# Contiguous start-up input runs with a split first adjacency load, and a reordered last-chunk projection, normalisation and store

A Trainium2 kernel in raw Bass, reviewed for correctness before it was run.

## The reference

~~~python
import numpy as np
import jax
import jax.numpy as jnp
def _softmax(x, axis=-1):
    return jax.nn.softmax(x, axis=axis)
def _gelu(x):
    return jax.nn.gelu(x, approximate=True)
def _silu(x):
    return jax.nn.silu(x)
def _sigmoid(x):
    return jax.nn.sigmoid(x)
def _layernorm(x, axis=-1, eps=1e-05):
    m = jnp.mean(x, axis=axis, keepdims=True)
    v = jnp.var(x, axis=axis, keepdims=True)
    return (x - m) / jnp.sqrt(v + eps)
def _scatter_add(tgt, idx, src, axis=0):
    return tgt.at[idx].add(src)
def _segment_sum(src, seg, n):
    return jax.ops.segment_sum(src, seg, n)
kernel_name = 'mk_adj_resnorm_d1_adj_r2_261cc5'
def setup_inputs(seed: int=0):
    np.random.seed(seed)
    _w = jnp.asarray
    def _rec_inputs():
        import jax
        import jax.numpy as jnp
        _gk = jax.random.key(seed)
        x = -8.776e-05 + 1 * jax.random.normal(jax.random.fold_in(_gk, 1), (4096, 256), jnp.float32)
        _a = jax.random.bernoulli(jax.random.fold_in(_gk, 2), 0.000976562, (4096, 4096))
        _a = jnp.logical_or(_a, jnp.eye(4096, dtype=bool))
        _af = _a.astype(jnp.float32)
        _af = _af * jax.random.uniform(jax.random.fold_in(_gk, 3), (4096, 4096), jnp.float32, 0.05, 1)
        adj = _af
        return (x, adj)
    x, adj = _rec_inputs()
    def _L0_gnn_setup():
        import jax, jax.numpy as jnp
        import numpy as np
        N = 5000
        IN_F = 256
        OUT_F = 256
        key = jax.random.key(seed)
        k1, k2, k3 = jax.random.split(key, 3)
        x = jax.random.normal(k1, (N, IN_F), dtype=jnp.float32)
        adj = jax.random.uniform(k2, (N, N), dtype=jnp.float32)
        stdv = 1.0 / np.sqrt(OUT_F)
        weight = jax.random.uniform(k3, (IN_F, OUT_F), dtype=jnp.float32, minval=-stdv, maxval=stdv)
        t = jnp.ones((1,), dtype=jnp.float32)
        return {'x': x, 'adj': adj, 't': t, 'weight': weight}
    _L0_gnn_all = _L0_gnn_setup()
    _L0_gnn_in = {k: v for k, v in _L0_gnn_all.items() if k in ('t', 'weight')}
    del _L0_gnn_all
    return {'x': x, 'adj': adj, 'L0_gnn_t': _L0_gnn_in['t'], 'L0_gnn_weight': _L0_gnn_in['weight']}
def reference(x, adj, L0_gnn_t, L0_gnn_weight):
    import jax
    import jax.numpy as jnp
    def _L0_gnn_ref(x, adj, t, weight):
        import jax, jax.numpy as jnp
        import numpy as np
        N = 5000
        IN_F = 256
        OUT_F = 256
        ts = t[0]
        support = x @ weight
        return (1.0 - ts) * support + ts * (adj @ support)
    x = _layernorm(x + _L0_gnn_ref(x, adj, L0_gnn_t, L0_gnn_weight), axis=-1)
    return x
_drawn_inputs = setup_inputs
def setup_inputs(seed=0):
    import zlib
    import numpy as np
    out = dict(_drawn_inputs(seed))
    spreads = {}
    factors = {}
    for name, (base, spread) in spreads.items():
        noise = np.random.default_rng([zlib.crc32(name.encode()), seed]).standard_normal(out[name].shape)
        drawn = base * np.exp(spread * noise) if base else spread * noise
        out[name] = jnp.asarray(drawn.astype(out[name].dtype))
    for name, factor in factors.items():
        out[name] = (out[name] * factor).astype(out[name].dtype)
    return out
~~~

## The kernel before

This version passed the check below.

~~~python
from contextlib import ExitStack
import concourse.bass as bass
import numpy as np
from concourse import mybir
P = 128
WIDE = 512
GROUP = 4
RING = 4
X_RING = 3
WARM = 8
X_PIECES = ((0, 1), (1, 1), (2, 1), (3, 1), (4, 2), (6, 2), (8, 4), (12, 4), (16, 4), (20, 4), (24, 4), (28, 4))
A_PIECES = ((0, 0, 1), (1, 0, 1), (0, 1, 1), (1, 1, 1), (0, 2, 1), (1, 2, 1), (0, 3, 1), (1, 3, 1),
            (2, 0, 2), (3, 0, 2), (2, 2, 2), (3, 2, 2))
EPS = 1e-5
def gnn_layernorm_kernel(nc, x_sta, xT, adjT, t, W, out):
    f32, f32r = mybir.dt.float32, mybir.dt.float32r
    ALU, ACT = mybir.AluOpType, mybir.ActivationFunctionType
    nodes, feats = out.shape
    BLOCKS = nodes // P
    KT = feats // P
    CHUNKS = nodes // WIDE
    GROUPS = BLOCKS // GROUP
    TILES = WIDE // P
    assert GROUPS == 2 * RING and KT == 2 and TILES == GROUP
    EARLY = sum(first < GROUP for first, _ in X_PIECES)
    SECOND = sum(first < 2 * GROUP for first, _ in X_PIECES)
    A_EARLY = sum(slot < 2 for slot, *_ in A_PIECES)
    TURNS = CHUNKS * GROUPS
    def seq(c, g):
        return 2 * g + c if c < 2 else c * GROUPS + g
    def chunk_group(n):
        return (n % 2, n // 2) if n < 2 * GROUPS else (n // GROUPS, n % GROUPS)
    def x_after(blocks):
        return sum(first < blocks for first, _ in X_PIECES)
    def a_after(slot):
        return max(q for q, piece in enumerate(A_PIECES) if piece[0] == slot) + 1
    LAST = [seq(c, GROUPS - 1) for c in range(CHUNKS)]
    PROJECT_AFTER = [LAST[c] + (3 if c == 1 else 1) for c in range(CHUNKS)]
    NORM_AFTER = [PROJECT_AFTER[c] + 4 for c in range(CHUNKS)]
    ctx = ExitStack()
    with ctx:
        def sb(name, shape, dt=f32):
            return ctx.enter_context(nc.sbuf_tensor(name, shape, dt))
        def sem(name):
            return ctx.enter_context(nc.semaphore(name))
        def sems(name, n):
            return [sem(f"{name}{i}") for i in range(n)]
        w_raw = sb("w_raw", [P, KT, feats])
        w_split = sb("w_split", [P, KT, 2 * feats], f32r)
        w_hi, w_lo = w_split[:, :, 0:feats], w_split[:, :, feats:2 * feats]
        x_raw = sb("x_raw", [P, X_RING, GROUP, feats])
        x_hi = sb("x_hi", [P, BLOCKS, feats], f32r)
        x_lo = sb("x_lo", [P, BLOCKS, feats], f32r)
        a_raw = sb("a_raw", [P, RING, GROUP, WIDE])
        a_hi = sb("a_hi", [P, RING, GROUP, WIDE], f32r)
        a_lo = sb("a_lo", [P, RING, GROUP, WIDE], f32r)
        xt = sb("xt", [P, 2, KT, WIDE])
        rows = sb("rows", [P, 2, TILES, feats])
        z = sb("z", [P, KT, WIDE])
        z_hi = sb("z_hi", [P, KT, WIDE], f32r)
        z_lo = sb("z_lo", [P, KT, WIDE], f32r)
        t_col = sb("t_col", [P, 1])
        omt_col = sb("omt_col", [P, 1])
        stats = sb("stats", [P, TILES, 6])
        mean_var = sb("mean_var", [P, TILES, 2])
        var_eps = sb("var_eps", [P, TILES])
        std = sb("std", [P, TILES])
        rstd0 = sb("rstd0", [P, TILES])
        newton_s = sb("newton_s", [P, TILES])
        newton_q = sb("newton_q", [P, TILES])
        newton_c = sb("newton_c", [P, TILES])
        rstd = sb("rstd", [P, TILES])
        shift = sb("shift", [P, TILES])
        eps_col = sb("eps_col", [P, 1])
        inv_var = sb("inv_var", [P, TILES])
        ident = sb("ident", [P, P], f32r)
        def y_tile(i):
            return x_raw[:, 0, i]
        def normed(c):
            return x_raw[:, 1 + c % 2]
        agg = [[ctx.enter_context(nc.psum_tensor(f"agg{i}{k}", [P, WIDE], f32)) for k in range(KT)]
               for i in range(2)]
        out_ps = [ctx.enter_context(nc.psum_tensor(f"out_ps{i}", [P, WIDE], f32)) for i in range(TILES)]
        zeros_ready = sem("zeros_ready")
        w_loaded, w_hi_ready, w_lo_ready = sem("w_loaded"), sem("w_hi_ready"), sem("w_lo_ready")
        t_loaded, omt_ready = sem("t_loaded"), sem("omt_ready")
        x_loaded = sems("x_loaded", len(X_PIECES))
        x0_hi_ready, x0_lo_ready = sem("x0_hi_ready"), sem("x0_lo_ready")
        x_hi_ready, x_lo_ready = sem("x_hi_ready"), sem("x_lo_ready")
        a0_loaded = sems("a0_loaded", len(A_PIECES))
        a0_hi_ready, a0_lo_ready = sem("a0_hi_ready"), sem("a0_lo_ready")
        a_loaded = sems("a_loaded", RING)
        a_hi_ready, a_lo_ready = sems("a_hi_ready", RING), sems("a_lo_ready", RING)
        a_used = sems("a_used", RING)
        agg0_ready = sem("agg0_ready")
        xt_loaded, rows_loaded = sems("xt_loaded", 2), sems("rows_loaded", 2)
        xt_scaled = sem("xt_scaled")
        z_ready, z_hi_ready, z_lo_ready = sems("z_ready", KT), sems("z_hi_ready", KT), sems("z_lo_ready", KT)
        prod_ready = sems("prod_ready", TILES)
        part_ready = sem("part_ready")
        y_ready = sems("y_ready", TILES)
        stats_ready, mean_var_ready = sem("stats_ready"), sem("mean_var_ready")
        var_eps_ready, std_ready, rstd0_ready = sem("var_eps_ready"), sem("std_ready"), sem("rstd0_ready")
        newton_s_ready, newton_q_ready, newton_c_ready = sem("newton_s_ready"), sem("newton_q_ready"), sem("newton_c_ready")
        rstd_ready, normed_ready = sem("rstd_ready"), sem("normed_ready")
        eps_ready, ones_ready, ident_ready = sem("eps_ready"), sem("ones_ready"), sem("ident_ready")
        shift_ready, act_normed_ready = sem("shift_ready"), sem("act_normed_ready")
        inv_var_ready = sem("inv_var_ready")
        act_stored = sem("act_stored")
        stored = sems("stored", 2)
        block = ctx.enter_context(nc.Block())
        def a_part(buf, q):
            slot, b, n = A_PIECES[q]
            return buf[:, slot, b:b + n]
        def x_part(buf, p):
            j, n = X_PIECES[p]
            return buf[:, j // GROUP % X_RING, j % GROUP:j % GROUP + n]
        def adj_part(q):
            slot, b, n = A_PIECES[q]
            c, g = chunk_group(slot)
            return adjT[c * GROUPS + g, :, b:b + n]
        @block.sync
        def _(sp):
            def load_x(p):
                j, n = X_PIECES[p]
                if j // GROUP >= X_RING:
                    if j // GROUP == X_RING:
                        sp.wait_ge(x0_lo_ready, EARLY)
                    else:
                        sp.wait_ge(x_lo_ready, x_after((j // GROUP - X_RING + 1) * GROUP) - EARLY)
                sp.dma_start(x_part(x_raw, p), x_sta[:, j:j + n]).then_inc(x_loaded[p], 16)
            def load_adj_piece(q):
                sp.dma_start(a_part(a_raw, q), adj_part(q)).then_inc(a0_loaded[q], 16)
            def load_adj(n):
                slot, turn = n % RING, n // RING
                c, g = chunk_group(n)
                if turn == 1:
                    sp.wait_ge(a0_lo_ready, a_after(slot))
                else:
                    sp.wait_ge(a_lo_ready[slot], turn - 1)
                sp.dma_start(a_raw[:, slot], adjT[c * GROUPS + g]).then_inc(a_loaded[slot], 16)
            def load_xt(c):
                if c >= 2:
                    for k in range(KT):
                        sp.wait_ge(z_ready[k], c - 1)
                sp.dma_start(xt[:, c % 2], xT[c]).then_inc(xt_loaded[c % 2], 16)
            def load_rows(c):
                if c >= 2:
                    for i in range(TILES):
                        sp.wait_ge(y_ready[i], c - 1)
                sp.dma_start(rows[:, c % 2], x_sta[:, c * TILES:(c + 1) * TILES]).then_inc(rows_loaded[c % 2], 16)
            def store(c):
                sp.wait_ge(normed_ready, (c + 1) * TILES)
                sp.dma_start(out[c * WIDE:(c + 1) * WIDE].rearrange("(i p) f -> p i f", p=P), normed(c)
                             ).then_inc(stored[c % 2], 16)
            load_x(0)
            load_adj_piece(1)
            load_x(1)
            load_adj_piece(3)
            load_x(2)
            load_adj_piece(4)
            load_adj_piece(5)
            load_x(3)
            load_adj_piece(6)
            load_adj_piece(7)
            load_x(4)
            load_adj_piece(8)
            load_adj_piece(9)
            load_x(5)
            load_adj_piece(10)
            load_adj_piece(11)
            sp.dma_start(t_col[:, :], t.partition_broadcast(P)).then_inc(t_loaded, 16)
            sp.dma_start(w_raw[:, :, :], W.rearrange("(k p) n -> p k n", p=P)).then_inc(w_loaded, 16)
            for n in range(RING, TURNS):
                c, g = chunk_group(n)
                if c == 0:
                    load_x(x_after(g * GROUP))
                load_adj(n)
                if c < 2 and g == 4:
                    load_xt(c)
                if c < 2 and g == 5:
                    load_rows(c)
                if c >= 2 and g == 4:
                    load_xt(c)
                if c >= 2 and g == 7 and c + 1 < CHUNKS:
                    load_rows(c)
                for d in range(CHUNKS - 1):
                    if n == min(NORM_AFTER[d] + RING, TURNS - 1):
                        store(d)
            c = CHUNKS - 1
            for i in range(2):
                sp.wait_ge(act_normed_ready, i + 1)
                sp.dma_start(out[c * WIDE + i * P:c * WIDE + (i + 1) * P], normed(c)[:, i]).then_inc(stored[c % 2], 16)
            sp.wait_ge(normed_ready, c * TILES + 1)
            sp.dma_start(out[c * WIDE + 2 * P:c * WIDE + 3 * P], normed(c)[:, 2]).then_inc(stored[c % 2], 16)
            sp.wait_ge(stored[0], 16 * (CHUNKS // 2))
            sp.wait_ge(stored[1], 16 * (CHUNKS // 2 - 1 + 3))
            sp.wait_ge(act_stored, 16)
        @block.scalar
        def _(act):
            def load_adj_piece(q):
                act.dma_start(a_part(a_raw, q), adj_part(q)).then_inc(a0_loaded[q], 16)
            def x_high(p):
                j, n = X_PIECES[p]
                act.wait_ge(x_loaded[p], 16)
                nc.scalar.activation(x_hi[:, j:j + n], x_part(x_raw, p), ACT.Copy).then_inc(x_hi_ready, 1)
            def a_high_piece(q):
                act.wait_ge(a0_loaded[q], 16)
                nc.scalar.activation(a_part(a_hi, q), a_part(a_raw, q), ACT.Copy).then_inc(a0_hi_ready, 1)
            def a_high(n):
                slot, turn = n % RING, n // RING
                act.wait_ge(a_loaded[slot], 16 * turn)
                act.wait_ge(a_used[slot], turn)
                nc.scalar.activation(a_hi[:, slot], a_raw[:, slot], ACT.Copy).then_inc(a_hi_ready[slot], 1)
            def z_high(c):
                for k in range(KT):
                    act.wait_ge(z_ready[k], c + 1)
                    if c:
                        act.wait_ge(prod_ready[TILES - 1], c)
                    nc.scalar.activation(z_hi[:, k], z[:, k], ACT.Copy).then_inc(z_hi_ready[k], 1)
            def root(c):
                act.wait_ge(var_eps_ready, c + 1)
                nc.scalar.activation(std[:, :], var_eps[:, :], ACT.Sqrt).then_inc(std_ready, 1)
            load_adj_piece(0)
            load_adj_piece(2)
            act.preload_act_table_set("sqrt_and_others")
            for q in range(A_EARLY):
                a_high_piece(q)
            for p in range(EARLY, SECOND):
                x_high(p)
                for q in (A_EARLY + 2 * (p - EARLY), A_EARLY + 2 * (p - EARLY) + 1):
                    a_high_piece(q)
            act.wait_ge(w_loaded, 16)
            nc.scalar.activation(w_hi[:, :, :], w_raw[:, :, :], ACT.Copy).then_inc(w_hi_ready, 1)
            for n in range(RING, TURNS):
                c, g = chunk_group(n)
                if c == 0:
                    x_high(x_after(g * GROUP))
                for d in range(CHUNKS - 1):
                    if n == LAST[d] + RING:
                        z_high(d)
                a_high(n)
                for d in range(CHUNKS - 1):
                    if n == NORM_AFTER[d]:
                        root(d)
            c = CHUNKS - 1
            act.wait_ge(prod_ready[TILES - 1], c)
            act.wait_ge(z_ready[0], c + 1)
            nc.scalar.activation(z_hi[:, 0], z[:, 0], ACT.Copy).then_inc(z_hi_ready[0], 1)
            for h in range(2):
                cols = slice(h * (WIDE // 2), (h + 1) * (WIDE // 2))
                act.wait_ge(z_ready[1], c + h + 1)
                nc.scalar.activation(z_hi[:, 1, cols], z[:, 1, cols], ACT.Copy).then_inc(z_hi_ready[1], 1)
            act.wait_ge(eps_ready, 1)
            act.wait_ge(stored[c % 2], 16 * (c // 2))
            for h in range(2):
                pair = slice(2 * h, 2 * h + 2)
                act.wait_ge(mean_var_ready, c * TILES + 2 * h + 2)
                nc.scalar.activation(std[:, pair], mean_var[:, pair, 1], ACT.Sqrt, bias=eps_col[:, :]).then_inc(std_ready, 1)
                act.wait_ge(shift_ready, h + 1)
                for i in ((0, 1), (3,))[h]:
                    nc.scalar.activation(normed(c)[:, i], out_ps[i][:, 0:feats], ACT.Identity, bias=shift[:, i:i + 1],
                                         scale=rstd[:, i:i + 1]).then_inc(act_normed_ready, 1)
            act.wait_ge(act_normed_ready, 3)
            act.dma_start(out[c * WIDE + 3 * P:c * WIDE + 4 * P], normed(c)[:, 3]).then_inc(act_stored, 16)
        @block.gpsimd
        def _(pool):
            def x_low(p):
                j, n = X_PIECES[p]
                pool.wait_ge(x0_hi_ready, p + 1)
                nc.gpsimd.tensor_tensor(x_lo[:, j:j + n], x_part(x_raw, p), x_hi[:, j:j + n].bitcast(f32), ALU.subtract
                                        ).then_inc(x0_lo_ready, 1)
            def scale_xt(c):
                pool.wait_ge(xt_loaded[c % 2], 16 * (c // 2 + 1))
                nc.gpsimd.tensor_tensor(xt[:, c % 2], xt[:, c % 2],
                                        omt_col[:, :].unsqueeze(2).broadcast_to([P, KT, WIDE]), ALU.mult
                                        ).then_inc(xt_scaled, 1)
            nc.gpsimd.memset(z_hi[:, 0].bitcast(f32), 0.0).then_inc(zeros_ready, 1)
            for p in range(EARLY):
                x_low(p)
            nc.gpsimd.memset(eps_col[:, :], EPS).then_inc(eps_ready, 1)
            nc.gpsimd.memset(z[:, 0, 0:P], 1.0).then_inc(ones_ready, 1)
            pool.wait_ge(ones_ready, 1)
            nc.gpsimd.affine_select(ident[:, :], z[:, 0, 0:P], pattern=[[-1, P]], base=0, channel_multiplier=1,
                                    compare_op=ALU.is_equal, fill=0.0).then_inc(ident_ready, 1)
            pool.wait_ge(omt_ready, 1)
            for c in range(CHUNKS):
                scale_xt(c)
        @block.vector
        def _(dve):
            def a_low(n):
                slot, turn = n % RING, n // RING
                dve.wait_ge(a_hi_ready[slot], turn)
                nc.vector.tensor_tensor(a_lo[:, slot], a_raw[:, slot], a_hi[:, slot].bitcast(f32), ALU.subtract
                                        ).then_inc(a_lo_ready[slot], 1)
            def make_z(c):
                dve.wait_ge(xt_scaled, c + 1)
                for k in range(KT):
                    if k == 0:
                        dve.wait_ge(agg0_ready, c + 1)
                    else:
                        dve.wait_ge(a_used[LAST[c] % RING], LAST[c] // RING + 1)
                    if c:
                        dve.wait_ge(z_hi_ready[k], c)
                        dve.wait_ge(z_lo_ready[k], c)
                    nc.vector.scalar_tensor_tensor(z[:, k], agg[c % 2][k][:, :], t_col[:, :], xt[:, c % 2, k],
                                                   ALU.mult, ALU.add).then_inc(z_ready[k], 1)
                for k in range(KT):
                    dve.wait_ge(z_hi_ready[k], c + 1)
                    if c:
                        dve.wait_ge(prod_ready[TILES - 1], c)
                    nc.vector.tensor_tensor(z_lo[:, k], z[:, k], z_hi[:, k].bitcast(f32), ALU.subtract
                                            ).then_inc(z_lo_ready[k], 1)
            def layernorm(c):
                dve.wait_ge(rows_loaded[c % 2], 16 * (c // 2 + 1))
                for i in range(TILES):
                    dve.wait_ge(prod_ready[i], c + 1)
                    if c:
                        dve.wait_ge(normed_ready, c * TILES)
                    nc.vector.tensor_tensor(y_tile(i), out_ps[i][:, 0:feats], rows[:, c % 2, i], ALU.add
                                            ).then_inc(part_ready, 1)
                for i in range(TILES):
                    dve.wait_ge(part_ready, c * TILES + i + 1)
                    nc.vector.tensor_tensor(y_tile(i), out_ps[i][:, feats:2 * feats], y_tile(i), ALU.add
                                            ).then_inc(y_ready[i], 1)
                for i in range(TILES):
                    dve.wait_ge(y_ready[i], c + 1)
                    nc.vector.bn_stats(stats[:, i], y_tile(i)).then_inc(stats_ready, 1)
                for i in range(TILES):
                    dve.wait_ge(stats_ready, c * TILES + i + 1)
                    nc.vector.bn_aggr(mean_var[:, i], stats[:, i]).then_inc(mean_var_ready, 1)
                dve.wait_ge(mean_var_ready, (c + 1) * TILES)
                nc.vector.tensor_scalar(var_eps[:, :], mean_var[:, :, 1], EPS, None, ALU.add).then_inc(var_eps_ready, 1)
                dve.wait_ge(std_ready, c + 1)
                nc.vector.reciprocal(rstd0[:, :], std[:, :]).then_inc(rstd0_ready, 1)
                dve.wait_ge(rstd0_ready, c + 1)
                nc.vector.tensor_tensor(newton_s[:, :], rstd0[:, :], rstd0[:, :], ALU.mult).then_inc(newton_s_ready, 1)
                dve.wait_ge(newton_s_ready, c + 1)
                nc.vector.tensor_tensor(newton_q[:, :], newton_s[:, :], var_eps[:, :], ALU.mult
                                        ).then_inc(newton_q_ready, 1)
                dve.wait_ge(newton_q_ready, c + 1)
                nc.vector.tensor_scalar(newton_c[:, :], newton_q[:, :], -0.5, 1.5, ALU.mult, ALU.add
                                        ).then_inc(newton_c_ready, 1)
                dve.wait_ge(newton_c_ready, c + 1)
                nc.vector.tensor_tensor(rstd[:, :], newton_c[:, :], rstd0[:, :], ALU.mult).then_inc(rstd_ready, 1)
                dve.wait_ge(rstd_ready, c + 1)
                if c >= 2:
                    dve.wait_ge(stored[c % 2], 16 * (c // 2))
                for i in range(TILES):
                    nc.vector.tensor_scalar(normed(c)[:, i], y_tile(i), mean_var[:, i, 0:1], rstd[:, i:i + 1],
                                            ALU.subtract, ALU.mult).then_inc(normed_ready, 1)
            def x_high(p):
                j, n = X_PIECES[p]
                dve.wait_ge(x_loaded[p], 16)
                nc.vector.tensor_copy(x_hi[:, j:j + n], x_part(x_raw, p)).then_inc(x0_hi_ready, 1)
            def x_low(p):
                j, n = X_PIECES[p]
                dve.wait_ge(x_hi_ready, p - EARLY + 1)
                nc.vector.tensor_tensor(x_lo[:, j:j + n], x_part(x_raw, p), x_hi[:, j:j + n].bitcast(f32), ALU.subtract
                                        ).then_inc(x_lo_ready, 1)
            def a_low_piece(q):
                dve.wait_ge(a0_hi_ready, q + 1)
                nc.vector.tensor_tensor(a_part(a_lo, q), a_part(a_raw, q), a_part(a_hi, q).bitcast(f32), ALU.subtract
                                        ).then_inc(a0_lo_ready, 1)
            x_high(0)
            a_low_piece(0)
            for p in range(1, EARLY):
                a_low_piece(2 * p - 1)
                x_high(p)
                a_low_piece(2 * p)
            a_low_piece(A_EARLY - 1)
            for p in range(EARLY, SECOND):
                x_low(p)
                for q in (A_EARLY + 2 * (p - EARLY), A_EARLY + 2 * (p - EARLY) + 1):
                    a_low_piece(q)
            dve.wait_ge(w_hi_ready, 1)
            nc.vector.tensor_tensor(w_lo[:, :, :], w_raw[:, :, :], w_hi[:, :, :].bitcast(f32), ALU.subtract
                                    ).then_inc(w_lo_ready, 1)
            dve.wait_ge(t_loaded, 16)
            nc.vector.tensor_scalar(omt_col[:, :], t_col[:, :], -1.0, 1.0, ALU.mult, ALU.add).then_inc(omt_ready, 1)
            for n in range(RING, TURNS):
                c, g = chunk_group(n)
                if c == 0:
                    x_low(x_after(g * GROUP))
                for d in range(CHUNKS - 1):
                    if n == LAST[d] + RING:
                        make_z(d)
                a_low(n)
                if n == 2 * GROUPS:
                    dve.wait_ge(x0_lo_ready, EARLY)
                    dve.wait_ge(x_lo_ready, len(X_PIECES) - EARLY)
                for d in range(CHUNKS - 1):
                    if n == NORM_AFTER[d]:
                        layernorm(d)
            c = CHUNKS - 1
            dve.wait_ge(xt_scaled, c + 1)
            dve.wait_ge(agg0_ready, c + 1)
            dve.wait_ge(prod_ready[TILES - 1], c)
            nc.vector.scalar_tensor_tensor(z[:, 0], agg[c % 2][0][:, :], t_col[:, :], xt[:, c % 2, 0],
                                           ALU.mult, ALU.add).then_inc(z_ready[0], 1)
            dve.wait_ge(z_hi_ready[0], c + 1)
            nc.vector.tensor_tensor(z_lo[:, 0], z[:, 0], z_hi[:, 0].bitcast(f32), ALU.subtract).then_inc(z_lo_ready[0], 1)
            dve.wait_ge(a_used[LAST[c] % RING], LAST[c] // RING + 1)
            halves = [slice(h * (WIDE // 2), (h + 1) * (WIDE // 2)) for h in range(2)]
            for h in range(2):
                nc.vector.scalar_tensor_tensor(z[:, 1, halves[h]], agg[c % 2][1][:, halves[h]], t_col[:, :],
                                               xt[:, c % 2, 1, halves[h]], ALU.mult, ALU.add).then_inc(z_ready[1], 1)
            for h in range(2):
                dve.wait_ge(z_hi_ready[1], c + h + 1)
                nc.vector.tensor_tensor(z_lo[:, 1, halves[h]], z[:, 1, halves[h]], z_hi[:, 1, halves[h]].bitcast(f32),
                                        ALU.subtract).then_inc(z_lo_ready[1], 1)
            for h in range(2):
                pair = slice(2 * h, 2 * h + 2)
                for i in (2 * h, 2 * h + 1):
                    dve.wait_ge(prod_ready[i], c + 1)
                    nc.vector.bn_stats(stats[:, i], out_ps[i][:, 0:feats]).then_inc(stats_ready, 1)
                for i in (2 * h, 2 * h + 1):
                    dve.wait_ge(stats_ready, c * TILES + i + 1)
                    nc.vector.bn_aggr(mean_var[:, i], stats[:, i]).then_inc(mean_var_ready, 1)
                dve.wait_ge(mean_var_ready, c * TILES + 2 * h + 2)
                nc.vector.tensor_scalar(var_eps[:, pair], mean_var[:, pair, 1], EPS, None, ALU.add
                                        ).then_inc(var_eps_ready, 1)
                dve.wait_ge(var_eps_ready, c + h + 1)
                nc.vector.reciprocal(inv_var[:, pair], var_eps[:, pair]).then_inc(inv_var_ready, 1)
                dve.wait_ge(inv_var_ready, h + 1)
                dve.wait_ge(std_ready, c + h + 1)
                nc.vector.tensor_tensor(rstd0[:, pair], inv_var[:, pair], std[:, pair], ALU.mult).then_inc(rstd0_ready, 1)
                dve.wait_ge(rstd0_ready, c + h + 1)
                nc.vector.scalar_tensor_tensor(newton_q[:, pair], std[:, pair], -0.5, rstd0[:, pair],
                                               ALU.mult, ALU.mult).then_inc(newton_q_ready, 1)
                dve.wait_ge(newton_q_ready, c + h + 1)
                nc.vector.scalar_tensor_tensor(rstd[:, pair], newton_q[:, pair], 1.5, rstd0[:, pair],
                                               ALU.add, ALU.mult).then_inc(rstd_ready, 1)
                dve.wait_ge(rstd_ready, c + h + 1)
                nc.vector.scalar_tensor_tensor(shift[:, pair], mean_var[:, pair, 0], -1.0, rstd[:, pair],
                                               ALU.mult, ALU.mult).then_inc(shift_ready, 1)
            dve.wait_ge(stored[c % 2], 16 * (c // 2))
            nc.vector.tensor_scalar(normed(c)[:, 2], out_ps[2][:, 0:feats], mean_var[:, 2, 0:1], rstd[:, 2:3],
                                    ALU.subtract, ALU.mult).then_inc(normed_ready, 1)
        @block.tensor
        def _(pe):
            def products(c, slot, j, b, k, first, last):
                bank = agg[c % 2][k][:, :]
                cols = slice(k * P, (k + 1) * P)
                nc.tensor.matmul(bank, x_hi[:, j, cols], a_hi[:, slot, b], start=first, stop=False)
                nc.tensor.matmul(bank, x_hi[:, j, cols], a_lo[:, slot, b], start=False, stop=False)
                return nc.tensor.matmul(bank, x_lo[:, j, cols], a_hi[:, slot, b], start=False, stop=last)
            def first_block():
                pe.wait_ge(x0_hi_ready, 1)
                pe.wait_ge(a0_hi_ready, 1)
                for k in range(KT):
                    nc.tensor.matmul(agg[0][k][:, :], x_hi[:, 0, k * P:(k + 1) * P], a_hi[:, 0, 0],
                                     start=True, stop=False)
                pe.wait_ge(x0_lo_ready, 1)
                for k in range(KT):
                    nc.tensor.matmul(agg[0][k][:, :], x_lo[:, 0, k * P:(k + 1) * P], a_hi[:, 0, 0],
                                     start=False, stop=False)
                pe.wait_ge(a0_lo_ready, 1)
                for k in range(KT):
                    nc.tensor.matmul(agg[0][k][:, :], x_hi[:, 0, k * P:(k + 1) * P], a_lo[:, 0, 0],
                                     start=False, stop=False)
            def piece(q):
                slot, first, count = A_PIECES[q]
                c, g = chunk_group(slot)
                pe.wait_ge(a0_lo_ready, q + 1)
                if g == 0:
                    pe.wait_ge(x0_lo_ready, first + 1)
                else:
                    pe.wait_ge(x_lo_ready, x_after(g * GROUP + first + count) - EARLY)
                for b in range(first, first + count):
                    j = g * GROUP + b
                    for k in range(KT):
                        done = products(c, slot, j, b, k, j == 0, False)
                if first + count == GROUP:
                    done.then_inc(a_used[slot], 1)
            def group(n):
                slot, turn = n % RING, n // RING
                c, g = chunk_group(n)
                pe.wait_ge(a_lo_ready[slot], turn)
                if c == 0:
                    pe.wait_ge(x_lo_ready, x_after((g + 1) * GROUP) - EARLY)
                for k in range(KT):
                    if c >= 2 and g == 0:
                        pe.wait_ge(z_ready[k], c - 1)
                    for b in range(GROUP):
                        j = g * GROUP + b
                        done = products(c, slot, j, b, k, j == 0, j == BLOCKS - 1)
                    if g == GROUPS - 1 and k == 0:
                        done.then_inc(agg0_ready, 1)
                done.then_inc(a_used[slot], 1)
            def project(c):
                for k in range(KT):
                    pe.wait_ge(z_lo_ready[k], c + 1)
                for i in range(TILES):
                    if c:
                        pe.wait_ge(y_ready[i], c)
                    cols = slice(i * P, (i + 1) * P)
                    dst = out_ps[i][:, 0:feats]
                    for k in range(KT):
                        nc.tensor.matmul(out_ps[i][:, :], z_hi[:, k, cols], w_split[:, k], start=(k == 0), stop=False)
                        done = nc.tensor.matmul(dst, z_lo[:, k, cols], w_hi[:, k], start=False, stop=(k == KT - 1))
                    done.then_inc(prod_ready[i], 1)
            def project_last():
                c = CHUNKS - 1
                def high_times_weights(i):
                    cols = slice(i * P, (i + 1) * P)
                    nc.tensor.matmul(out_ps[i][:, 0:feats], z_hi[:, 1, cols], w_hi[:, 1], start=False, stop=False)
                    nc.tensor.matmul(out_ps[i][:, 0:feats], z_hi[:, 1, cols], w_lo[:, 1], start=False, stop=False)
                def low_times_weights(i):
                    cols = slice(i * P, (i + 1) * P)
                    nc.tensor.matmul(out_ps[i][:, 0:feats], z_lo[:, 1, cols], w_hi[:, 1], start=False, stop=True
                                     ).then_inc(prod_ready[i], 1)
                pe.wait_ge(z_lo_ready[0], c + 1)
                pe.wait_ge(ident_ready, 1)
                for h in range(2):
                    pair = (2 * h, 2 * h + 1)
                    for i in pair:
                        cols = slice(i * P, (i + 1) * P)
                        dst = out_ps[i][:, 0:feats]
                        pe.wait_ge(y_ready[i], c)
                        nc.tensor.matmul(dst, z_hi[:, 0, cols], w_hi[:, 0], start=True, stop=False)
                        nc.tensor.matmul(dst, z_hi[:, 0, cols], w_lo[:, 0], start=False, stop=False)
                        nc.tensor.matmul(dst, z_lo[:, 0, cols], w_hi[:, 0], start=False, stop=False)
                    for i in pair:
                        dst = out_ps[i][:, 0:feats]
                        nc.tensor.matmul(dst, ident[:, :], x_hi[:, c * TILES + i], start=False, stop=False)
                        nc.tensor.matmul(dst, ident[:, :], x_lo[:, c * TILES + i], start=False, stop=False)
                    pe.wait_ge(z_hi_ready[1], c + h + 1)
                    if h == 0:
                        high_times_weights(0)
                        pe.wait_ge(z_lo_ready[1], c + 1)
                        low_times_weights(0)
                        high_times_weights(1)
                        low_times_weights(1)
                    else:
                        pe.wait_ge(z_lo_ready[1], c + 2)
                        for i in pair:
                            high_times_weights(i)
                            low_times_weights(i)
            pe.wait_ge(zeros_ready, 1)
            for _ in range(WARM):
                nc.tensor.matmul(out_ps[0][:, :], z_hi[:, 0, 0:P], z_hi[:, 0], start=True, stop=True)
            first_block()
            for q in range(1, len(A_PIECES)):
                piece(q)
            for n in range(RING, TURNS):
                group(n)
                for d in range(CHUNKS - 1):
                    if n == PROJECT_AFTER[d]:
                        if d == 0:
                            pe.wait_ge(w_lo_ready, 1)
                        project(d)
            project_last()
def kernel(x, adj, L0_gnn_t, L0_gnn_weight):
    import concourse.bacc as bacc
    from concourse.bass_utils import run_bass_kernel_spmd
    nodes, feats = x.shape
    blocks, chunks = nodes // P, nodes // WIDE
    x_sta = x.reshape(blocks, P, feats).transpose(1, 0, 2)
    xT = x.reshape(chunks, WIDE, feats // P, P).transpose(0, 3, 2, 1)
    adjT = adj.reshape(chunks, WIDE, blocks // GROUP, GROUP, P).transpose(0, 2, 4, 3, 1)
    adjT = adjT.reshape(chunks * (blocks // GROUP), P, GROUP, WIDE)
    arrays = {"in_x": x_sta, "in_xT": xT, "in_adjT": adjT, "in_t": L0_gnn_t, "in_W": L0_gnn_weight}
    arrays = {name: np.ascontiguousarray(a) for name, a in arrays.items()}
    nc = bacc.Bacc("TRN2", target_bir_lowering=False, num_devices=1)
    args = [nc.dram_tensor(name, a.shape, mybir.dt.from_np(a.dtype), kind="ExternalInput").ap()
            for name, a in arrays.items()]
    out = nc.dram_tensor("out", (nodes, feats), mybir.dt.float32, kind="ExternalOutput").ap()
    gnn_layernorm_kernel(nc, *args, out)
    return run_bass_kernel_spmd(nc, [arrays], core_ids=[0]).results[0]["out"]
~~~

## The change

The change shortens the two ends of the kernel. At the start, feature and adjacency pieces are packed on the host into contiguous runs, and the first adjacency block is loaded as two 64-partition halves from the SP and ACT queues. At the end, the tensor engine fills its wait for the second half of `z` with work for the other tiles. The small layernorm arithmetic runs once over all four tiles, and normalising and storing are shared evenly between ACT and DVE/SP.

~~~diff
--- before.py
+++ after.py
@@ -6,14 +6,14 @@
 WIDE = 512
 GROUP = 4
 RING = 4
 X_RING = 3
-WARM = 8
+WARM = 9
 X_PIECES = ((0, 1), (1, 1), (2, 1), (3, 1), (4, 2), (6, 2), (8, 4), (12, 4), (16, 4), (20, 4), (24, 4), (28, 4))
 A_PIECES = ((0, 0, 1), (1, 0, 1), (0, 1, 1), (1, 1, 1), (0, 2, 1), (1, 2, 1), (0, 3, 1), (1, 3, 1),
             (2, 0, 2), (3, 0, 2), (2, 2, 2), (3, 2, 2))
 EPS = 1e-5
-def gnn_layernorm_kernel(nc, x_sta, xT, adjT, t, W, out):
+def gnn_layernorm_kernel(nc, x_rows, x_run, adj_run, xT, adjT, t, W, out):
     f32, f32r = mybir.dt.float32, mybir.dt.float32r
     ALU, ACT = mybir.AluOpType, mybir.ActivationFunctionType
     nodes, feats = out.shape
     BLOCKS = nodes // P
@@ -114,12 +114,15 @@
             return buf[:, slot, b:b + n]
         def x_part(buf, p):
             j, n = X_PIECES[p]
             return buf[:, j // GROUP % X_RING, j % GROUP:j % GROUP + n]
-        def adj_part(q):
-            slot, b, n = A_PIECES[q]
-            c, g = chunk_group(slot)
-            return adjT[c * GROUPS + g, :, b:b + n]
+        def x_source(p):
+            j, n = X_PIECES[p]
+            return x_run[j * P * feats:(j + n) * P * feats].rearrange("(p j f) -> p j f", p=P, j=n)
+        def adj_source(q):
+            first = P * WIDE * sum(piece[2] for piece in A_PIECES[:q])
+            n = A_PIECES[q][2]
+            return adj_run[first:first + n * P * WIDE].rearrange("(p b w) -> p b w", p=P, b=n)
         @block.sync
         def _(sp):
             def load_x(p):
                 j, n = X_PIECES[p]
@@ -127,11 +130,11 @@
                     if j // GROUP == X_RING:
                         sp.wait_ge(x0_lo_ready, EARLY)
                     else:
                         sp.wait_ge(x_lo_ready, x_after((j // GROUP - X_RING + 1) * GROUP) - EARLY)
-                sp.dma_start(x_part(x_raw, p), x_sta[:, j:j + n]).then_inc(x_loaded[p], 16)
+                sp.dma_start(x_part(x_raw, p), x_source(p)).then_inc(x_loaded[p], 16)
             def load_adj_piece(q):
-                sp.dma_start(a_part(a_raw, q), adj_part(q)).then_inc(a0_loaded[q], 16)
+                sp.dma_start(a_part(a_raw, q), adj_source(q)).then_inc(a0_loaded[q], 16)
             def load_adj(n):
                 slot, turn = n % RING, n // RING
                 c, g = chunk_group(n)
                 if turn == 1:
@@ -147,15 +150,15 @@
             def load_rows(c):
                 if c >= 2:
                     for i in range(TILES):
                         sp.wait_ge(y_ready[i], c - 1)
-                sp.dma_start(rows[:, c % 2], x_sta[:, c * TILES:(c + 1) * TILES]).then_inc(rows_loaded[c % 2], 16)
+                sp.dma_start(rows[:, c % 2], x_rows[c]).then_inc(rows_loaded[c % 2], 16)
             def store(c):
                 sp.wait_ge(normed_ready, (c + 1) * TILES)
                 sp.dma_start(out[c * WIDE:(c + 1) * WIDE].rearrange("(i p) f -> p i f", p=P), normed(c)
                              ).then_inc(stored[c % 2], 16)
             load_x(0)
-            load_adj_piece(1)
+            sp.dma_start(a_part(a_raw, 0)[P // 2:P], adj_source(0)[P // 2:P]).then_inc(a0_loaded[0], 16)
             load_x(1)
             load_adj_piece(3)
             load_x(2)
             load_adj_piece(4)
@@ -188,25 +191,24 @@
                     if n == min(NORM_AFTER[d] + RING, TURNS - 1):
                         store(d)
             c = CHUNKS - 1
             for i in range(2):
-                sp.wait_ge(act_normed_ready, i + 1)
-                sp.dma_start(out[c * WIDE + i * P:c * WIDE + (i + 1) * P], normed(c)[:, i]).then_inc(stored[c % 2], 16)
-            sp.wait_ge(normed_ready, c * TILES + 1)
-            sp.dma_start(out[c * WIDE + 2 * P:c * WIDE + 3 * P], normed(c)[:, 2]).then_inc(stored[c % 2], 16)
+                sp.wait_ge(normed_ready, c * TILES + i + 1)
+                sp.dma_start(out[c * WIDE + (2 + i) * P:c * WIDE + (3 + i) * P], normed(c)[:, 2 + i]
+                             ).then_inc(stored[c % 2], 16)
             sp.wait_ge(stored[0], 16 * (CHUNKS // 2))
-            sp.wait_ge(stored[1], 16 * (CHUNKS // 2 - 1 + 3))
-            sp.wait_ge(act_stored, 16)
+            sp.wait_ge(stored[1], 16 * (CHUNKS // 2 - 1 + 2))
+            sp.wait_ge(act_stored, 16 * 2)
         @block.scalar
         def _(act):
             def load_adj_piece(q):
-                act.dma_start(a_part(a_raw, q), adj_part(q)).then_inc(a0_loaded[q], 16)
+                act.dma_start(a_part(a_raw, q), adj_source(q)).then_inc(a0_loaded[q], 16)
             def x_high(p):
                 j, n = X_PIECES[p]
                 act.wait_ge(x_loaded[p], 16)
                 nc.scalar.activation(x_hi[:, j:j + n], x_part(x_raw, p), ACT.Copy).then_inc(x_hi_ready, 1)
             def a_high_piece(q):
-                act.wait_ge(a0_loaded[q], 16)
+                act.wait_ge(a0_loaded[q], 32 if q == 0 else 16)
                 nc.scalar.activation(a_part(a_hi, q), a_part(a_raw, q), ACT.Copy).then_inc(a0_hi_ready, 1)
             def a_high(n):
                 slot, turn = n % RING, n // RING
                 act.wait_ge(a_loaded[slot], 16 * turn)
@@ -220,9 +222,10 @@
                     nc.scalar.activation(z_hi[:, k], z[:, k], ACT.Copy).then_inc(z_hi_ready[k], 1)
             def root(c):
                 act.wait_ge(var_eps_ready, c + 1)
                 nc.scalar.activation(std[:, :], var_eps[:, :], ACT.Sqrt).then_inc(std_ready, 1)
-            load_adj_piece(0)
+            act.dma_start(a_part(a_raw, 0)[0:P // 2], adj_source(0)[0:P // 2]).then_inc(a0_loaded[0], 16)
+            load_adj_piece(1)
             load_adj_piece(2)
             act.preload_act_table_set("sqrt_and_others")
             for q in range(A_EARLY):
                 a_high_piece(q)
@@ -252,18 +255,17 @@
                 act.wait_ge(z_ready[1], c + h + 1)
                 nc.scalar.activation(z_hi[:, 1, cols], z[:, 1, cols], ACT.Copy).then_inc(z_hi_ready[1], 1)
             act.wait_ge(eps_ready, 1)
             act.wait_ge(stored[c % 2], 16 * (c // 2))
-            for h in range(2):
-                pair = slice(2 * h, 2 * h + 2)
-                act.wait_ge(mean_var_ready, c * TILES + 2 * h + 2)
-                nc.scalar.activation(std[:, pair], mean_var[:, pair, 1], ACT.Sqrt, bias=eps_col[:, :]).then_inc(std_ready, 1)
-                act.wait_ge(shift_ready, h + 1)
-                for i in ((0, 1), (3,))[h]:
-                    nc.scalar.activation(normed(c)[:, i], out_ps[i][:, 0:feats], ACT.Identity, bias=shift[:, i:i + 1],
-                                         scale=rstd[:, i:i + 1]).then_inc(act_normed_ready, 1)
-            act.wait_ge(act_normed_ready, 3)
-            act.dma_start(out[c * WIDE + 3 * P:c * WIDE + 4 * P], normed(c)[:, 3]).then_inc(act_stored, 16)
+            act.wait_ge(mean_var_ready, (c + 1) * TILES)
+            nc.scalar.activation(std[:, :], mean_var[:, :, 1], ACT.Sqrt, bias=eps_col[:, :]).then_inc(std_ready, 1)
+            act.wait_ge(shift_ready, 1)
+            for i in range(2):
+                nc.scalar.activation(normed(c)[:, i], out_ps[i][:, 0:feats], ACT.Identity, bias=shift[:, i:i + 1],
+                                     scale=rstd[:, i:i + 1]).then_inc(act_normed_ready, 1)
+            for i in range(2):
+                act.wait_ge(act_normed_ready, i + 1)
+                act.dma_start(out[c * WIDE + i * P:c * WIDE + (i + 1) * P], normed(c)[:, i]).then_inc(act_stored, 16)
         @block.gpsimd
         def _(pool):
             def x_low(p):
                 j, n = X_PIECES[p]
@@ -408,36 +410,35 @@
             for h in range(2):
                 dve.wait_ge(z_hi_ready[1], c + h + 1)
                 nc.vector.tensor_tensor(z_lo[:, 1, halves[h]], z[:, 1, halves[h]], z_hi[:, 1, halves[h]].bitcast(f32),
                                         ALU.subtract).then_inc(z_lo_ready[1], 1)
-            for h in range(2):
-                pair = slice(2 * h, 2 * h + 2)
-                for i in (2 * h, 2 * h + 1):
+            for tiles in ((0, 1), (2,), (3,)):
+                for i in tiles:
                     dve.wait_ge(prod_ready[i], c + 1)
                     nc.vector.bn_stats(stats[:, i], out_ps[i][:, 0:feats]).then_inc(stats_ready, 1)
-                for i in (2 * h, 2 * h + 1):
+                for i in tiles:
                     dve.wait_ge(stats_ready, c * TILES + i + 1)
                     nc.vector.bn_aggr(mean_var[:, i], stats[:, i]).then_inc(mean_var_ready, 1)
-                dve.wait_ge(mean_var_ready, c * TILES + 2 * h + 2)
-                nc.vector.tensor_scalar(var_eps[:, pair], mean_var[:, pair, 1], EPS, None, ALU.add
-                                        ).then_inc(var_eps_ready, 1)
-                dve.wait_ge(var_eps_ready, c + h + 1)
-                nc.vector.reciprocal(inv_var[:, pair], var_eps[:, pair]).then_inc(inv_var_ready, 1)
-                dve.wait_ge(inv_var_ready, h + 1)
-                dve.wait_ge(std_ready, c + h + 1)
-                nc.vector.tensor_tensor(rstd0[:, pair], inv_var[:, pair], std[:, pair], ALU.mult).then_inc(rstd0_ready, 1)
-                dve.wait_ge(rstd0_ready, c + h + 1)
-                nc.vector.scalar_tensor_tensor(newton_q[:, pair], std[:, pair], -0.5, rstd0[:, pair],
-                                               ALU.mult, ALU.mult).then_inc(newton_q_ready, 1)
-                dve.wait_ge(newton_q_ready, c + h + 1)
-                nc.vector.scalar_tensor_tensor(rstd[:, pair], newton_q[:, pair], 1.5, rstd0[:, pair],
-                                               ALU.add, ALU.mult).then_inc(rstd_ready, 1)
-                dve.wait_ge(rstd_ready, c + h + 1)
-                nc.vector.scalar_tensor_tensor(shift[:, pair], mean_var[:, pair, 0], -1.0, rstd[:, pair],
-                                               ALU.mult, ALU.mult).then_inc(shift_ready, 1)
+            dve.wait_ge(mean_var_ready, (c + 1) * TILES)
+            nc.vector.tensor_scalar(var_eps[:, :], mean_var[:, :, 1], EPS, None, ALU.add).then_inc(var_eps_ready, 1)
+            dve.wait_ge(var_eps_ready, c + 1)
+            nc.vector.reciprocal(inv_var[:, :], var_eps[:, :]).then_inc(inv_var_ready, 1)
+            dve.wait_ge(inv_var_ready, 1)
+            dve.wait_ge(std_ready, c + 1)
+            nc.vector.tensor_tensor(rstd0[:, :], inv_var[:, :], std[:, :], ALU.mult).then_inc(rstd0_ready, 1)
+            dve.wait_ge(rstd0_ready, c + 1)
+            nc.vector.scalar_tensor_tensor(newton_q[:, :], std[:, :], -0.5, rstd0[:, :], ALU.mult, ALU.mult
+                                           ).then_inc(newton_q_ready, 1)
+            dve.wait_ge(newton_q_ready, c + 1)
+            nc.vector.scalar_tensor_tensor(rstd[:, :], newton_q[:, :], 1.5, rstd0[:, :], ALU.add, ALU.mult
+                                           ).then_inc(rstd_ready, 1)
+            dve.wait_ge(rstd_ready, c + 1)
+            nc.vector.scalar_tensor_tensor(shift[:, :], mean_var[:, :, 0], -1.0, rstd[:, :], ALU.mult, ALU.mult
+                                           ).then_inc(shift_ready, 1)
             dve.wait_ge(stored[c % 2], 16 * (c // 2))
-            nc.vector.tensor_scalar(normed(c)[:, 2], out_ps[2][:, 0:feats], mean_var[:, 2, 0:1], rstd[:, 2:3],
-                                    ALU.subtract, ALU.mult).then_inc(normed_ready, 1)
+            for i in range(2, TILES):
+                nc.vector.tensor_scalar(normed(c)[:, i], out_ps[i][:, 0:feats], mean_var[:, i, 0:1], rstd[:, i:i + 1],
+                                        ALU.subtract, ALU.mult).then_inc(normed_ready, 1)
         @block.tensor
         def _(pe):
             def products(c, slot, j, b, k, first, last):
                 bank = agg[c % 2][k][:, :]
@@ -509,35 +510,39 @@
                 def low_times_weights(i):
                     cols = slice(i * P, (i + 1) * P)
                     nc.tensor.matmul(out_ps[i][:, 0:feats], z_lo[:, 1, cols], w_hi[:, 1], start=False, stop=True
                                      ).then_inc(prod_ready[i], 1)
+                def first_half_times_weights(i):
+                    cols = slice(i * P, (i + 1) * P)
+                    dst = out_ps[i][:, 0:feats]
+                    pe.wait_ge(y_ready[i], c)
+                    nc.tensor.matmul(dst, z_hi[:, 0, cols], w_hi[:, 0], start=True, stop=False)
+                    nc.tensor.matmul(dst, z_hi[:, 0, cols], w_lo[:, 0], start=False, stop=False)
+                    nc.tensor.matmul(dst, z_lo[:, 0, cols], w_hi[:, 0], start=False, stop=False)
+                def add_features(i):
+                    dst = out_ps[i][:, 0:feats]
+                    nc.tensor.matmul(dst, ident[:, :], x_hi[:, c * TILES + i], start=False, stop=False)
+                    nc.tensor.matmul(dst, ident[:, :], x_lo[:, c * TILES + i], start=False, stop=False)
                 pe.wait_ge(z_lo_ready[0], c + 1)
                 pe.wait_ge(ident_ready, 1)
-                for h in range(2):
-                    pair = (2 * h, 2 * h + 1)
-                    for i in pair:
-                        cols = slice(i * P, (i + 1) * P)
-                        dst = out_ps[i][:, 0:feats]
-                        pe.wait_ge(y_ready[i], c)
-                        nc.tensor.matmul(dst, z_hi[:, 0, cols], w_hi[:, 0], start=True, stop=False)
-                        nc.tensor.matmul(dst, z_hi[:, 0, cols], w_lo[:, 0], start=False, stop=False)
-                        nc.tensor.matmul(dst, z_lo[:, 0, cols], w_hi[:, 0], start=False, stop=False)
-                    for i in pair:
-                        dst = out_ps[i][:, 0:feats]
-                        nc.tensor.matmul(dst, ident[:, :], x_hi[:, c * TILES + i], start=False, stop=False)
-                        nc.tensor.matmul(dst, ident[:, :], x_lo[:, c * TILES + i], start=False, stop=False)
-                    pe.wait_ge(z_hi_ready[1], c + h + 1)
-                    if h == 0:
-                        high_times_weights(0)
-                        pe.wait_ge(z_lo_ready[1], c + 1)
-                        low_times_weights(0)
-                        high_times_weights(1)
-                        low_times_weights(1)
-                    else:
-                        pe.wait_ge(z_lo_ready[1], c + 2)
-                        for i in pair:
-                            high_times_weights(i)
-                            low_times_weights(i)
+                for i in (0, 1):
+                    first_half_times_weights(i)
+                for i in (0, 1):
+                    add_features(i)
+                for i in (2, 3):
+                    first_half_times_weights(i)
+                pe.wait_ge(z_hi_ready[1], c + 1)
+                pe.wait_ge(z_lo_ready[1], c + 1)
+                for i in (0, 1):
+                    high_times_weights(i)
+                    low_times_weights(i)
+                for i in (2, 3):
+                    add_features(i)
+                pe.wait_ge(z_hi_ready[1], c + 2)
+                pe.wait_ge(z_lo_ready[1], c + 2)
+                for i in (2, 3):
+                    high_times_weights(i)
+                    low_times_weights(i)
             pe.wait_ge(zeros_ready, 1)
             for _ in range(WARM):
                 nc.tensor.matmul(out_ps[0][:, :], z_hi[:, 0, 0:P], z_hi[:, 0], start=True, stop=True)
             first_block()
@@ -555,13 +560,17 @@
     import concourse.bacc as bacc
     from concourse.bass_utils import run_bass_kernel_spmd
     nodes, feats = x.shape
     blocks, chunks = nodes // P, nodes // WIDE
-    x_sta = x.reshape(blocks, P, feats).transpose(1, 0, 2)
+    x_rows = x.reshape(chunks, WIDE // P, P, feats).transpose(0, 2, 1, 3)
+    x_blocks = x.reshape(blocks, P, feats)
+    x_run = np.concatenate([x_blocks[j:j + n].transpose(1, 0, 2).ravel() for j, n in X_PIECES])
     xT = x.reshape(chunks, WIDE, feats // P, P).transpose(0, 3, 2, 1)
     adjT = adj.reshape(chunks, WIDE, blocks // GROUP, GROUP, P).transpose(0, 2, 4, 3, 1)
     adjT = adjT.reshape(chunks * (blocks // GROUP), P, GROUP, WIDE)
-    arrays = {"in_x": x_sta, "in_xT": xT, "in_adjT": adjT, "in_t": L0_gnn_t, "in_W": L0_gnn_weight}
+    adj_run = np.concatenate([adjT[slot % 2 * (blocks // GROUP) + slot // 2, :, b:b + n].ravel()
+                              for slot, b, n in A_PIECES])
+    arrays = {"in_x": x_rows, "in_x_run": x_run, "in_adj_run": adj_run, "in_xT": xT, "in_adjT": adjT, "in_t": L0_gnn_t, "in_W": L0_gnn_weight}
     arrays = {name: np.ascontiguousarray(a) for name, a in arrays.items()}
     nc = bacc.Bacc("TRN2", target_bir_lowering=False, num_devices=1)
     args = [nc.dram_tensor(name, a.shape, mybir.dt.from_np(a.dtype), kind="ExternalInput").ap()
             for name, a in arrays.items()]
~~~

## The check

The check is the build for the chip, then a run in the instruction-level simulator with its race detector on. The run must end, and the outputs must be finite and agree with the reference within bounds. The ways it can end:

A. it passes
B. a data race: two accesses to the same memory (SBUF, PSUM or DRAM) that nothing orders, a PSUM bank conflict among them
C. a semaphore race: a wait that different increments can meet, or an increment or clear that is not ordered with a wait and can change what the wait sees
D. deadlock or hang: instructions wait on each other for ever, whether the build finds the cycle, the simulator stops, or the run times out
E. NaN or inf turns up in an output or on the way
F. wrong values: finite, but they differ from the reference by more than the check allows
G. a read of memory that was never written or still holds another tile's data, or an access out of bounds
H. the build refuses the kernel: no space, an operand or instruction that the hardware rules do not allow, or a check of the builder such as low-precision accumulation
I. the chip stops the program with an error

## The review, before the run

**Host layout against device views.**
- `x_run` concatenates each piece as (p, block, f) in `X_PIECES` order. The pieces cover blocks 0–31 without gaps, so offset `j * P * feats` is right and `"(p j f) -> p j f"` matches.
- `adj_run` uses row `slot % 2 * 8 + slot // 2`, which equals `c * GROUPS + g` from `chunk_group`. Its offsets are the running sum of piece sizes.
- `x_rows[c]` is [128, 4, 256], the same values as the old `x_sta` slice.
- The dict order matches the new parameter list.

**Start-up loads, the place deserving least trust.**
- Piece 0 is two DMAs on different queues, to partitions 0–63 and 64–127. Each adds 16 to `a0_loaded[0]`.
- The only waiter is `act.wait_ge(a0_loaded[q], 32 if q == 0 else 16)`. The total is exactly 32, so no partial completion can meet the wait.
- The destinations are disjoint. DVE reads the block only after `a0_hi_ready`, which follows that wait.
- Piece 1 moved to ACT and left SP. Pieces 0–11 are each fully loaded once.
- Reload of slot 0 still waits for `a0_lo_ready`.
- A ninth warm-up matmul adds only another write of zeros to `out_ps[0]`.

**Projection of the last chunk (c = 7).**
- `first_half_times_weights(i)` waits for `y_ready[i] >= 7`, the last read of that bank by `layernorm(6)`.
- All four accumulations are now open together, but each `out_ps[i]` is its own 2 KiB bank. Each has one `start=True` first, so no group clears another's written-bits.
- `z_hi_ready[1]` and `z_lo_ready[1]` stand at 7 before the chunk and go to 8 and 9. Waits for `c + 1` cover columns 0–255 (tiles 0, 1); waits for `c + 2` cover tiles 2, 3.
- Both feature matmuls precede the `stop=True` matmul of their tile, for tiles 2 and 3 as well.

**Statistics and normalisation.**
- `stats_ready` and `mean_var_ready` run from 28 to 32, and DVE issues in order 0, 1, 2, 3, so `c * TILES + i + 1` is exact.
- `var_eps_ready`, `std_ready`, `rstd0_ready`, `newton_q_ready` and `rstd_ready` go from 7 to 8 in one step, and every wait is `c + 1`. `inv_var_ready` and `shift_ready` go to 1 and are waited for at 1. No pairwise count remains.
- ACT's `Sqrt` waits for `mean_var_ready` 32, which DVE posts before waiting for `std_ready`, so there is no cycle.
- DVE reads a bank only after `prod_ready[i] >= 8`, when PE is finished with it. ACT reads banks 0 and 1 after `shift_ready`, so after DVE's `bn_stats`; DVE then reads banks 2 and 3. No bank is shared at one time.
- The rsqrt refinement formula is unchanged.

**Stores and buffer reuse.**
- `normed(7)` is `x_raw[:, 2]`, last stored for chunk 5. ACT and DVE both wait for `stored[1] >= 48`, which is chunks 1, 3 and 5.
- The last stores cannot meet those waits early. They need `normed_ready` 29 or 30, which DVE posts after its own wait and after ACT's `Sqrt`, itself after ACT's wait.
- SP stores tiles 2 and 3 at 29 and 30; ACT stores tiles 0 and 1 at `act_normed_ready` 1 and 2.
- Final totals: `stored[0]` 64, `stored[1]` 48 + 32 = 80 = `16 * (4 - 1 + 2)`, `act_stored` 32. All match.

**Deadlock.** The chain is PE `prod_ready`, DVE statistics, ACT `Sqrt`, DVE `shift`, ACT and DVE normalise, stores. It is acyclic. `store(6)` at n = 63 needs only `layernorm(6)`, issued at n = 60.

**Numerics and space.** Only summation order changes for tiles 2 and 3. No buffer or semaphore was added.

The remaining doubt is a checker objecting to one semaphore raised from two DMA queues, although the wait needs both.

Chances: A 92%, B 2%, C 2%, D 1%, E 0.5%, F 1%, G 0.5%, H 1%, I 0%.

Forecast: A

## The result

The version passed the check. It also gave the right result on a Trainium2 chip.

## Which parts matter

Each of these was run through the same check:

- the change without its part at lines 157 to 198 (from `load_adj_piece(1)`) of the kernel before: failed with a data race ("RaceCondition: Single-core race (core 0) / WRITE(a_raw) without proper synchronization with prior op WRITE(a_raw) that updates a0_loaded1 to 16, but this WRITE only waited on a0_loaded1 >= 0. Both are SDMA packets (numbered per (queue, engine) ring, over the whole run, in the order their producers registered them): prior is packets on HWDGE queue of SP (qSPDynamicHW) engines 0,1,2,3,4,5,6,7,8,9,10,11,12,13,14,15 (#1 on engine 0); current is packets on HWDGE queue of Activation (qActDynamicHW) engines 0,1,2,3,4,5,6,7,8,9,10,11,12,13,14,15 (#1 on engine 0)")
- the change without its part at lines 256 to 439 (from `for h in range(2):`) of the kernel before: deadlocked ("DeadlockException: Deadlock detected! / simulate(): machine quiescent with 5 timeline(s) still parked — deadlock: /   core 0 I-265: parked on SemWait { wait: SyncWait { sync_type: semaphore, id: 182, ant_name: Some("normed_ready"), wait_mode: sem_ge_imm, wait_value: Some(30), wait_reg: None }, receive_overhead_ns: 0 }")

## Why

**First adjacency piece.** SP loads partitions 64–127 and ACT loads partitions 0–63, and each adds 16 to `a0_loaded[0]`. The only wait on that semaphore is `act.wait_ge(a0_loaded[q], 32 if q == 0 else 16)`. The total is exactly 32, so the wait cannot pass with part of either half missing. The DMA page of the Trainium skill says that when two DMAs in flight share a semaphore, a count below the full sum does not tell which bytes have landed. A wait of 16 here could pass with bytes of both halves missing. That slip was not run.

**Piece 1 moves from SP to ACT.** The SP line is replaced by the half load, and ACT gains `load_adj_piece(1)`. The run that left out the part at lines 157 to 198 kept the SP line, so both queues wrote the same part of `a_raw`. Nothing orders SP's issue against ACT's, and the tool reported a write-write race: "this WRITE only waited on a0_loaded1 >= 0". Removing the SP line is therefore needed once ACT loads piece 1. By reading, that mixture also leaves `a0_loaded[0]` at 16 against a wait of 32. The race was reported first, so that consequence was not shown.

**Last-chunk handover.** Seven `layernorm` calls bring `normed_ready` to 28. The new DVE loop `for i in range(2, TILES)` adds two, and SP waits for 29 and then 30.

The run that left out the part at lines 256 to 439 put back the old ACT and DVE tails against the new SP tail. In code order, the old DVE tail ends with a single normalise of tile 2, which raises the count to 29. SP's second tail wait asks for 30. SP is the waiter, DVE is the only engine that could raise the count, and its code holds no further increment of it. The tool printed that wait, `normed_ready` with `wait_value: Some(30)`.

The closing counts agree too. `stored[1]` gets 48 from chunks 1, 3 and 5 and 32 from the tail, which is `16 * (CHUNKS // 2 - 1 + 2)` = 80. ACT's two stores give `act_stored` 32.

**Single-pass statistics.** Increments and waits were cut together. `var_eps_ready`, `std_ready`, `rstd0_ready`, `newton_q_ready` and `rstd_ready` go from 7 to 8 and are waited for at `c + 1`. A leftover `c + h + 1` with h = 1 would ask for 9 and hang; not run. ACT's `Sqrt` waits for `mean_var_ready` 32, which DVE posts before its wait on `std_ready`, so there is no cycle.

**Projection.** All four groups are open at once, but each `out_ps[i]` is [128, 512] fp32, a whole bank. The PSUM page says a starting matmul clears written-bits over its own bank only, so no group disturbs another. Within each bank the order of matmuls is the same as before. The waits at `c + 1` and `c + 2` match the two column halves of `z`. A version with the projection part left out was not run.

**Host packing.** `x_run` and `adj_run` are concatenated in the order of `X_PIECES` and `A_PIECES`, and `x_source` and `adj_source` use the same sums. A wrong offset would read the wrong data or run past the array; not run.

**Not settled.** The two partial versions each restored several edits together. They show that the halves of the change depend on one another, not that each single line is needed. Whether the change made the kernel faster is not shown.

## On a chip

A simulator pass alone leaves open whether real DMA and engine timing exposes an ordering that the race detector does not model; here the result states that the version also gave the right result on a Trainium2 chip. That is a reported outcome with no number of runs and no timing, so it does not speak for every timing or for any gain in speed.

## The review in hindsight

The forecast was right. The partial versions bear out two of its checks: "Piece 1 moved to ACT and left SP. Pieces 0–11 are each fully loaded once" is what the first one breaks, and "SP stores tiles 2 and 3 at 29 and 30" is what the second one breaks. The check that the last stores cannot satisfy the `stored[1] >= 48` waits early was also needed and correct.

The numerics line has a real flaw. "Only summation order changes for tiles 2 and 3" is wrong on both sides. For every tile the bank still receives first-half products, features, then second-half products, so the order within a bank is unchanged. What did change is tile 3's normalisation: ACT's `Identity` with `shift` and `rstd` became DVE's subtract and multiply. Following each bank, and then each output tile, through both versions would have shown this. It did not affect the outcome.

"No buffer or semaphore was added" holds on chip, but two DRAM inputs, `x_run` and `adj_run`, were added.

## What to carry to other kernels

When a load moves from one queue to another, confirm that the old issue is gone as well as the new one present; a load left on both queues with nothing ordering the two is a write-write race. When producers of a semaphore are rearranged, recount every increment from the start against each wait, because a consumer updated alone can wait for a count that never comes. When two DMAs in flight together share a semaphore, a wait below the full sum of their increments can pass before the data has landed; check also that no other DMA can raise that semaphore before the wait is met.
